# A change to a kernel

A Trainium2 kernel in raw Bass. Each change is traced through the code before it is run; then its result is given, and at the end why.

## The inputs

The reference program's inputs, by name, type and shape:

~~~text
x: float32 [32, 256, 128]
adj: float32 [32, 256, 256]
L0_gnn_w_se: float32 [3, 128]
L0_gnn_b_se: float32 [3]
L0_gnn_conv1_w: float32 [128, 128, 1]
L0_gnn_bn1_g: float32 [128]
L0_gnn_bn1_b: float32 [128]
L0_gnn_bn1_m: float32 [128]
L0_gnn_bn1_v: float32 [128]
L0_gnn_conv2_w: float32 [128, 128, 17]
L0_gnn_bn2_g: float32 [128]
L0_gnn_bn2_b: float32 [128]
L0_gnn_bn2_m: float32 [128]
L0_gnn_bn2_v: float32 [128]
L0_gnn_w_msg: float32 [128, 128]
L0_gnn_b_msg: float32 [128]
L0_gnn_w_ih: float32 [384, 256]
L0_gnn_b_ih: float32 [384]
L0_gnn_w_hh: float32 [384, 128]
L0_gnn_b_hh: float32 [384]
~~~

## The kernel

This version passes the check below. Parts that the changes do not touch are left out, as marked.

~~~python
from contextlib import ExitStack
import numpy as np
import concourse.bass as bass
from concourse import mybir
ALU = mybir.AluOpType
ACT = mybir.ActivationFunctionType
F32 = mybir.dt.float32
F32R = mybir.dt.float32r
P = 128
B = 32
N = 256
TAPS = 17
PAD = 8
EPS = 1e-5
GB = 8
NG = B // GB
C = GB * N
PH = 4
# ... lines 19 to 21 left out
CH = 512
NC = C // CH
MB = N // P
NB = CH // P
TG = TAPS // 4
SL = GB * J
QS = SL // NC
KIND = 16
Q = GB // 4
MW = P + 4
D2, D3, H3, F0, F1, F2, F3, E1, E3 = range(9)
NS = 9
# ... lines 34 to 41 left out
G1, G2, B1, B2, M1, M2, V1, V2, BIR, BIZ, BHR, BHZ, BHN, BIN = range(14)
KNM = 14
IDN = 15
NCST = IDN + P
ISD1, ISD2, SC1, SC2, SH1, SH2, TM1, TM2, BR, BZ, BH, NSC2 = range(12)
NVEC = 12
W1, HHR, HHZ, HHN, ICR, ICZ, ICN, IMR, IMZ, IMN = range(10)
NW = 10
NF = 2
SM = NF * P
SQH, SQL = 12, 13
def build(nc, xt_d, xn_d, adj_d, wsm_d, wm_d, wcv_d, cst_d, bmsg_d, out_d):
    with ExitStack() as ctx:
        def sb(name, shape, dt=F32):
            return ctx.enter_context(nc.sbuf_tensor(name, shape, dt))
        def sem(name):
            return ctx.enter_context(nc.semaphore(name))
        x = sb("x", [P, C])
        xs = sb("xs", [P, 2, CH])
        x_hi, x_lo = sb("x_hi", [P, C], F32R), sb("x_lo", [P, C], F32R)
        xn = sb("xn", [P, C // P, P])
        adj = sb("adj", [P, 2, 2, MB, N])
        H = sb("H", [P, PH, SL])
        EF = sb("EF", [P, 2, 10, QS])
        V_hi, V_lo = sb("V_hi", [P, NS, SL], F32R), sb("V_lo", [P, NS, SL], F32R)
# ... lines 67 to 69 left out
        w_hi, w_lo = w_hl[:, 0], w_hl[:, 1]
        wm = sb("wm", [P, MW])
        cst = sb("cst", [P, NCST])
        vec = sb("vec", [P, NVEC])
# ... lines 74 to 78 left out
        LR = sb("LR", [P, 2, N], F32R)
# ... lines 80 to 94 left out
        E_all = ef[:, 0:4 * SL].rearrange("p (c j) -> p c j", c=4)
        F_one = ef[:, 4 * SL:5 * SL]
        w_first = hn[:, 1, 0:SM]
        w_rest = adj[:, 1, :, :, :].rearrange("p b m n -> p (b m n)")[:, 0:(NW - NF) * P]
        taps = xn
        tapsum = [x[:, i * CH:(i + 1) * CH].rearrange("p (g o) -> p g o", g=TG) for i in range(4)]
        tapsum.append(hn[:, 0, :].rearrange("p (g o) -> p g o", g=TG))
        last_tap = z[:, 1, 0:P].rearrange("p (g o) -> p g o", g=1)
        bmsg = z[0:2, 1, P:P + MW]
        x_first = r
        bank = [ctx.enter_context(nc.psum_tensor(f"bank{i}", [P, CH], F32)) for i in range(8)]
        conv1_bank = bank[0]
        msg_bank = [bank[1], bank[7]]
        lr_bank = [bank[6], bank[1]]
        turn_bank = [bank[6], bank[6], bank[6], bank[0]]
        r_bank, z_bank, in_bank, hn_bank = bank[2], bank[3], bank[4], bank[5]
# ... lines 111 to 116 stand in the diff
        xn_loaded = [sem(f"xn_loaded{k}") for k in range(NC)]
        adj_loaded = [sem(f"adj_loaded{s}") for s in range(2)]
        out_stored = [sem(f"out_stored{k}") for k in range(NC)]
        cst_loaded, bias_loaded, taps_loaded = sem("cst_loaded"), sem("bias_loaded"), sem("taps_loaded")
        small_loaded = [sem("small_loaded0"), sem("small_loaded1")]
        wm_loaded = sem("wm_loaded")
        pconst_ready, eps_added, pool_step = sem("pconst_ready"), sem("eps_added"), sem("pool_step")
        vec_ready, setup_step = sem("vec_ready"), sem("setup_step")
        whi_ready, small_ready, gatesw_ready = sem("whi_ready"), sem("small_ready"), sem("gatesw_ready")
        tapsum_ready, cwhi_ready, cw_ready = sem("tapsum_ready"), sem("cwhi_ready"), sem("cw_ready")
        xhi_ready, x_ready = sem("xhi_ready"), sem("x_ready")
        conv1_done, h_ready = sem("conv1_done"), sem("h_ready")
        rows_step, rows_ready = sem("rows_step"), sem("rows_ready")
        lr_done, lr_ready = sem("lr_done"), sem("lr_ready")
        msg_done, msg_ready = sem("msg_done"), sem("msg_ready")
# ... lines 132 to 137 stand in the diff
        conv2_done, s_ready, prod_used = sem("conv2_done"), sem("s_ready"), sem("prod_used")
        t_step, t_ready, chi_ready, c_ready = sem("t_step"), sem("t_ready"), sem("chi_ready"), sem("c_ready")
        gx_done, rhn_done, in_done, z_done = sem("gx_done"), sem("rhn_done"), sem("in_done"), sem("z_done")
        r_ready, hn_ready, z_ready, n_ready = sem("r_ready"), sem("hn_ready"), sem("z_ready"), sem("n_ready")
        gated_ready, narg_ready, diff_ready, f_ready = (
            sem("gated_ready"), sem("narg_ready"), sem("diff_ready"), sem("f_ready"))
        shift_ready, act_out_ready = sem("shift_ready"), sem("act_out_ready")
        turn_done, y_ready = sem("turn_done"), sem("y_ready")
        stats_ready, mv_ready, rstd_ready, out_ready = (
            sem("stats_ready"), sem("mv_ready"), sem("rstd_ready"), sem("out_ready"))
        block = ctx.enter_context(nc.Block())
        def chunk(t, k):
            return t[:, k * CH:(k + 1) * CH]
# ... lines 151 to 154 left out
        def part(t, s, k):
            return t[:, s, k * QS:(k + 1) * QS]
# ... lines 157 to 164 left out
        def f32(ap):
            return ap.bitcast(F32)
        @block.sync
        def _(sp):
            def load_x(g, k):
                sp.dma_start(chunk(x, k), xt_d[g, :, k * CH:(k + 1) * CH]).then_inc(x_loaded[k], 16)
            def load_xs(g, k):
                sp.dma_start(xs[:, k % 2], xt_d[g, :, k * CH:(k + 1) * CH]).then_inc(xs_loaded[k % 2], 16)
# ... lines 173 to 175 left out
            def load_adj(g, pair):
                sp.dma_start(adj[:, pair % 2], adj_d[g, pair]).then_inc(adj_loaded[pair % 2], 16)
            def store(g, k, last=False):
                if not last:
                    sp.wait_ge(out_ready, 4 * g + k + 1)
                elif k == 1:
                    sp.wait_ge(act_out_ready, 1)
                else:
                    sp.wait_ge(out_ready, 4 * g + k + (1 if k == 0 else 0))
                sp.dma_start(out_d[g, :, NB * k:NB * k + NB, :],
                             xn[:, NB * k:NB * k + NB, :]).then_inc(out_stored[k], 16)
# ... lines 187 to 203 stand in the diff
            load_adj_late(0, 2)
            sp.wait_ge(sum23_ready, 1)
            for k in range(NC):
                load_x(0, k)
            load_adj_late(0, 3)
            sp.wait_ge(cw_ready, NP - 1)
            for k in range(NC):
                load_xn(0, k)
            with sp.Fori(0, NG - 1) as g:
                sp.wait_ge(t_ready, 4)
                for s in range(2):
                    sp.wait_ge(msg_done, 8 * g + 2 * s + 6)
                    load_xs(g + 1, s)
                    sp.wait_ge(a_ready, 8 * g + 2 * s + 6)
                    load_adj(g + 1, s)
                for k in range(NC):
                    if k < 2:
                        sp.wait_ge(msg_done, 8 * g + 2 * k + 10)
                        load_xs(g + 1, k + 2)
                    sp.wait_ge(diff_ready, 4 * g + k + 1)
# ... lines 224 to 228 left out
                for k in range(NC):
                    sp.wait_ge(out_stored[k], 16 * g + 16)
# ... lines 231 to 233 left out
            for k in range(NC):
                sp.wait_ge(out_stored[k], 16 * NG)
        @block.tensor
        def _(pe):
            def mm(out, lhs, rhs, start=False, stop=False):
                return nc.tensor.matmul(out, lhs, rhs, start=start, stop=stop, skip_group_check=True)
            def three(out, w_h, w_l, v_h, v_l, start, stop):
# ... lines 241 to 251 stand in the diff
                    pe.wait_ge(msg_ready, 8 * g + b - 1)
                out, k = both_blocks(msg_bank[b % 2]), b // 2
                src = x_first[:, k - 2] if first and k >= 2 else xs[:, k % 2]
                rows = bmsg_r[:, :].rearrange("p (o d) -> p o d", o=1).broadcast_to([P, MB, MW])
                mm(out, ones_r[:, :], rows, start=True)
                for mb in range(MB):
# ... lines 258 to 268 stand in the diff
                pe.wait_ge(lr_ready, 2 * g + q + 1)
                if q == 1:
                    pe.wait_ge(exp_ready, 8 * g + 4)
                for mb in range(MB):
                    for i in range(4):
                        rows = slice(32 * i, 32 * i + KIND)
                        last = mm(dist_bank[i][:, mb * N:(mb + 1) * N], LR[rows, 0, mb * P:(mb + 1) * P],
                                  LR[rows, 1, :], start=True, stop=True)
                        if mb == MB - 1:
                            last.then_inc(dist_done, 1)
            def gather(g, b, first):
# ... lines 280 to 289 stand in the diff
                    pe.wait_ge(m_ready, 4 * g + pair - 1)
                for mb in range(MB):
                    last = mm(nmp_bank[pair % 2][:, (b % 2) * N:(b % 2 + 1) * N], msg[:, b, mb, :],
                              A[b % 4][:, mb * N:(mb + 1) * N], start=(mb == 0), stop=(mb == MB - 1))
                last.then_inc(nmp_done, 1)
# ... lines 295 to 300 stand in the diff
                elif n == 3:
                    pe.wait_ge(vb_ready, 4 * g)
                if first and n == 6:
# ... lines 304 to 314 stand in the diff
                    if (n - 2) % 3 == 0:
                        pe.wait_ge(s_ready, 3 * g + (n - 2) // 3 + 1)
                    else:
                        pe.wait_ge(prod_used, 6 * g + (n - 2) - (n - 2) // 3)
                for t in range(TG + extra):
                    w = 4 * t if t == TG else (4 * t + f if f < 4 else TAPS + TG * (f - 4) + t)
                    vh, vl = (V[:, slot, :].rearrange("p (b j) -> p b j", b=GB)[:, :, t:t + NI]
                              for V in (V_hi, V_lo))
                    last = three(conv2_bank[n % 2][:, :], cw_hi[:, w, :], cw_lo[:, w, :], vh, vl, t == 0,
                                 t == TG + extra - 1)
                last.then_inc(conv2_done, 1)
# ... lines 326 to 340 stand in the diff
                        gather(g, n - 1, first)
            def gates(g, k, last):
                xk, mk, ck = ((chunk(a, k), chunk(b, k)) for a, b in ((x_hi, x_lo), (m_hi, m_lo), (c_hi, c_lo)))
                def part(out, w, v, start=False, stop=False):
                    return three(out[:, :], w_hi[:, w, :], w_lo[:, w, :], v[0], v[1], start, stop)
                if k >= 1:
                    pe.wait_ge(r_ready, 4 * g + k)
                part(r_bank, HHR, xk, start=True)
                if k >= 1:
                    pe.wait_ge(hn_ready, 4 * g + k)
                part(hn_bank, HHN, xk, start=True, stop=True)
# ... lines 352 to 369 stand in the diff
                part(in_bank, ICN, ck, stop=True).then_inc(in_done, 1)
# ... lines 371 to 377 stand in the diff
                elif k == NC - 1 and not last:
                    pe.wait_ge(h_ready, 4 * g + 8)
                for j in range(NB):
                    turned = nc.tensor.transpose(turn_bank[k][:, j * P:(j + 1) * P],
                                                 r[:, k % 2, j * P:(j + 1) * P], cst[:, IDN:IDN + P])
                turned.then_inc(turn_done, 1)
            def gru_stage(g, last):
                for k in range(NC):
                    gates(g, k, last)
# ... lines 387 to 407 stand in the diff
                gru_stage(g, False)
                mix_stage(g + 1, False)
            gru_stage(NG - 1, True)
        @block.scalar
        def _(act):
            def v(c):
                return vec[:, c:c + 1]
            def split_x(g, k, first):
                if first and k >= 2:
                    act.wait_ge(x_first_loaded[k - 2], 16)
                    src = x_first[:, k - 2]
                else:
                    act.wait_ge(xs_loaded[k % 2], 32 * g + 16 * (k // 2) + (16 if first else 0))
                    src = xs[:, k % 2]
# ... lines 422 to 430 stand in the diff
                act.wait_ge(msg_done, 8 * g + b + 1)
# ... lines 432 to 442 stand in the diff
                if b >= 4:
                    act.wait_ge(nmp_done, 8 * g + b - 3)
                nc.scalar.activation(A[b % 4], dist_bank[b % 4][:, :], ACT.Exp).then_inc(exp_ready, 1)
# ... lines 446 to 454 stand in the diff
            def slot_high(slot, src, n):
                act.wait_ge(slot_diff, n)
                nc.scalar.activation(V_hi[:, slot, :], src, ACT.Copy).then_inc(slot_hi, 1)
            def late_hi(g, k):
                act.wait_ge(ef_ready, 4 * g + k - 3)
                nc.scalar.activation(V_hi[:, F0:F3 + 1, k * QS:(k + 1) * QS], EF[:, k % 2, 4:8, :], ACT.Copy)
                nc.scalar.activation(V_hi[:, E1:E3 + 1, k * QS:(k + 1) * QS], odd_e(k), ACT.Copy).then_inc(vbhi_ready, 1)
            def shared(g, j, first):
# ... lines 463 to 465 left out
                if first:
                    act.wait_ge(*((cw_ready, 2), (slot_diff, 4), (slot_lo, 6))[j])
                src, dst = conv2_bank[(3 * j) % 2][:, :], (S_first if first else S_later)[j]
                nc.scalar.activation(dst, src, ACT.Identity,
                                     bias=(v(SH2) if j == 0 else 0.0), scale=v(SC2)).then_inc(s_ready, 1)
            def relu2(g, c):
                act.wait_ge(t_ready, 4 * g + c + 1)
# ... lines 473 to 485 stand in the diff
                    weights(g, 3)
                    taps_hi()
                    slot_high(F1, F_one, 3)
# ... lines 489 to 521 left out
                last.then_inc(act_out_ready, 1)
            def gru_stage(g, last):
# ... lines 524 to 530 stand in the diff
                    nc.scalar.activation(hn[:, k % 2, :], hn_bank[:, :], ACT.Identity, bias=v(BH),
# ... lines 532 to 579 stand in the diff
                mix_stage(g + 1, False)
            gru_stage(NG - 1, True)
        @block.gpsimd
        def _(pool):
            def rsqrt(dst, src, eps, n):
                shape = [P, dst.shape[1]]
                nc.gpsimd.tensor_tensor(dst, src, eps.broadcast_to(shape), ALU.add).then_inc(eps_added, 1)
                pool.wait_ge(eps_added, n)
                return nc.gpsimd.tensor_tensor(dst, dst, pconst[:, 2:3].broadcast_to(shape), ALU.pow)
            def pair(t, c):
                return t[:, c:c + 2]
            steps = [0]
            def step(dst, a, b, op):
                nc.gpsimd.tensor_tensor(dst, a, b, op).then_inc(pool_step, 1)
                steps[0] += 1
                pool.wait_ge(pool_step, steps[0])
# ... lines 596 to 598 left out
            pool.wait_ge(cst_loaded, 16)
            rsqrt(pair(vec, ISD1), pair(cst, V1), pconst[:, 0:1], 1).then_inc(eps_added, 1)
# ... lines 601 to 611 stand in the diff
                      4 * g + k + 3).then_inc(rstd_ready, 1)
            with pool.Fori(0, NG - 1) as g:
                for k in range(NC):
                    chunk_rstd(g, k)
            for k in range(NC):
                chunk_rstd(NG - 1, k)
                if k == 1:
                    pool.wait_ge(rstd_ready, 4 * (NG - 1) + k + 1)
                    part = slice(NB * k, NB * k + NB)
# ... lines 621 to 624 left out
        def _(dve):
            steps = [0]
            def step(ins):
                steps[0] += 1
                ins.then_inc(setup_step, 1)
                dve.wait_ge(setup_step, steps[0])
# ... lines 631 to 634 left out
            TT, TS, STT = nc.vector.tensor_tensor, nc.vector.tensor_scalar, nc.vector.scalar_tensor_tensor
            def setup_small():
                rows = H[:, :, :].rearrange("p c (b j) -> p (c b) j", b=GB)
                nc.vector.memset(rows[:, :, 0:JP], 0.0)
                nc.vector.memset(rows[:, :, JP + NI:J], 0.0)
                nc.vector.memset(f32(U[:, :, :, :, :]), 0.0)
                nc.vector.memset(f32(ones_r[:, :]), 0.0)
                step(nc.vector.memset(f32(bmsg_r[:, :]), 0.0))
                nc.vector.memset(f32(ones_r[0:2, :]), 1.0)
# ... lines 644 to 651 stand in the diff
                dve.wait_ge(cst_loaded, 16)
                STT(bmsg_r[0:2, :], f32(bmsg_r[0:2, :]), con(KNM, 2), bmsg, ALU.mult,
                    ALU.add).then_inc(small_ready, 1)
            def setup_bias():
                dve.wait_ge(vec_ready, 1)
                step(TS(v(NSC2), v(SC2), -1.0, None, ALU.mult))
            def setup_sum(i, a, b):
                t = taps[:, :, :].rearrange("p (g k) o -> p g k o", k=4)
# ... lines 660 to 665 stand in the diff
            def setup_sum_lo(s, n):
                dve.wait_ge(cwhi_ready, n)
                return TT(lo_sums[:, s], tapsum[s], f32(hi_sums[:, s]), ALU.subtract)
            def setup_last_tap_lo(n):
                dve.wait_ge(cwhi_ready, n)
                return TT(cw_lo[:, TAPS - 1:TAPS, :], last_tap, f32(cw_hi[:, TAPS - 1:TAPS, :]),
                          ALU.subtract)
            def setup_taps_lo(f, n):
                dve.wait_ge(cwhi_ready, n)
                dst, src, hi = (t[:, 0:TAPS - 1, :].rearrange("p (g k) o -> p g k o", k=4)[:, :, f]
                                for t in (cw_lo, taps, cw_hi))
                return TT(dst, src, f32(hi), ALU.subtract)
            def split_x(g, k, first):
                dve.wait_ge(xhi_ready, 4 * g + k + 1)
                src = x_first[:, k - 2] if first and k >= 2 else xs[:, k % 2]
                TT(chunk(x_lo, k), src, f32(chunk(x_hi, k)), ALU.subtract).then_inc(x_ready, 1)
            def shifted(a, n, q):
                flat = H[:, :, :].rearrange("p a b -> p (a b)")
                at = a * SL + q * QS + 1
                return flat[:, at:at + n * SL].rearrange("p (a b) -> p a b", a=n)[:, :, 0:QS]
            def early_differences(g, k):
# ... lines 687 to 696 stand in the diff
                TT(E_all[:, 0:2], H[:, 0:2, :], H[:, 2:4, :], ALU.subtract)
            def slots_e_high():
                flat = H[:, :, :].rearrange("p a b -> p (a b)")
                TT(E_all[:, 2:4], H[:, 2:4, :], flat[:, 1:2 * SL + 1].rearrange("p (a b) -> p a b", a=2),
                   ALU.subtract).then_inc(slot_diff, 1)
            def slot_f(c, used):
                dve.wait_ge(slot_lo if used else slot_diff, used or 1)
                nxt = E_all[:, c + 1] if c < 3 else ef[:, 1:SL + 1]
                TT(F_one, E_all[:, c], nxt, ALU.subtract).then_inc(slot_diff, 1)
            def slot_low(slot, src, n):
                dve.wait_ge(slot_hi, n)
                TT(V_lo[:, slot, :], src, f32(V_hi[:, slot, :]), ALU.subtract).then_inc(slot_lo, 1)
            def late_differences_e(g, k):
                cols = slice(k * QS, (k + 1) * QS)
                TT(EF[:, k % 2, 0:2, :], H[:, 0:2, cols], H[:, 2:4, cols], ALU.subtract)
                TT(EF[:, k % 2, 2:4, :], H[:, 2:4, cols], shifted(0, 2, k), ALU.subtract).then_inc(e_ready, 1)
            def late_differences_f(g, k):
# ... lines 714 to 716 left out
                TT(EF[:, k % 2, 4:7, :], EF[:, k % 2, 0:3, :], EF[:, k % 2, 1:4, :], ALU.subtract).then_inc(ef_ready, 1)
            def late_lo(g, k):
# ... lines 719 to 721 left out
                TT(V_lo[:, E1:E3 + 1, cols], odd_e(k), f32(V_hi[:, E1:E3 + 1, cols]),
                   ALU.subtract).then_inc(vb_ready, 1)
            def rows(g, q, first=False):
                dve.wait_ge(msg_ready, 8 * g + 4 * q + 4)
                if not first or q == 1:
                    dve.wait_ge(lr_done, 2 * g + q)
                s = S[:, q].rearrange("p m b c -> p (m b) c")[:, :, 0:3]
                s2 = s.rearrange("p e (o c) -> p e o c", o=1).broadcast_to([P, MB * 4, 2, 3])
                left, right = (U[:, i].rearrange("p m b k -> p (m b) k") for i in range(2))
                hi, lo = (left[:, :, c:c + 6].rearrange("p e (o c) -> p e o c", o=2) for c in (0, 6))
                twice = right[:, :, 0:12].rearrange("p e (o h c) -> p e o h c", o=2, h=2)
                at = 6 * g + 3 * q
                nc.vector.tensor_copy(hi, s2)
                TT(sq3[:, :, :], s, s, ALU.mult).then_inc(rows_step, 1)
                dve.wait_ge(rows_step, at + 1)
                TT(lo, s2, f32(hi), ALU.subtract)
                TS(twice[:, :, :, 0, :], f32(hi), 2.0, None, ALU.mult)
                TT(sq[:, :, :], sq3[:, :, 0:1], sq3[:, :, 1:2], ALU.add).then_inc(rows_step, 1)
                dve.wait_ge(rows_step, at + 2)
                TS(twice[:, :, :, 1, :], f32(lo), 2.0, None, ALU.mult)
                for dst in (sqn[:, :, :], left[:, :, SQH:SQH + 1], right[:, :, SQH + 2:SQH + 3]):
                    last = STT(dst, sq[:, :, :], -1.0, sq3[:, :, 2:3], ALU.mult, ALU.subtract)
                last.then_inc(rows_step, 1)
                dve.wait_ge(rows_step, at + 3)
                TT(left[:, :, SQL:SQL + 1], sqn[:, :, :], f32(left[:, :, SQH:SQH + 1]), ALU.subtract)
                TT(right[:, :, SQL + 2:SQL + 3], sqn[:, :, :], f32(right[:, :, SQH + 2:SQH + 3]),
                   ALU.subtract).then_inc(rows_ready, 1)
# ... lines 749 to 758 left out
            def product(g, j, side, first):
# ... lines 760 to 766 left out
                src, shr = conv2_bank[n % 2][:, :], (S_first if first else S_later)[j]
                STT(dst, grid(src), v(NSC2 if side else SC2), grid(shr), ALU.mult, ALU.add).then_inc(prod_used, 1)
            def conv_sum(g, c, first):
# ... lines 770 to 772 left out
                if c < 2:
                    TT(t, p1, t, ALU.add).then_inc(t_step, 1)
                    dve.wait_ge(t_step, 4 * g + 2 * c + 1)
                    TT(t, t, phase(x, c), ALU.add).then_inc(t_ready, 1)
                    TT(p1, p1, phase(x, c + 2), ALU.add).then_inc(t_step, 1)
                else:
                    dve.wait_ge(t_step, 4 * g + 2 * (c - 2) + 2)
                    TT(t, p1, t, ALU.subtract).then_inc(t_ready, 1)
            def conv_lo(g, c):
                dve.wait_ge(chi_ready, 4 * g + c + 1)
                STT(phase(c_lo, c), inner(c), 0.0, f32(phase(c_hi, c)), ALU.max, ALU.subtract).then_inc(c_ready, 1)
            def node_rows(k):
                return xn[:, NB * k:NB * k + NB, :]
            def residual(g, k):
                dve.wait_ge(turn_done, 4 * g + k + 1)
                dve.wait_ge(xn_loaded[k], 16 * g + 16)
                STT(node_rows(k), node_rows(k), 4.0, turn_bank[k][:, :].rearrange("p (a d) -> p a d", a=NB), ALU.mult,
                    ALU.add).then_inc(y_ready, 1)
            def norm_stats(g, k):
                dve.wait_ge(y_ready, 4 * g + k + 1)
# ... lines 793 to 805 left out
            def mix_stage(g, prev):
# ... lines 807 to 814 left out
                    late_differences_f(g, k)
                rows(g, 1, first)
                if first:
                    dve.wait_ge(va_ready, NC)
                    slots_e_low()
                    setup_sum_lo(1, 3).then_inc(cw_ready, 1)
                    slots_e_high()
                    setup_sum_lo(2, 4).then_inc(cw_ready, 1)
                    slot_f(0, 0)
                    mask(g, 0)
                    slot_low(E1, E_all[:, 1], 1)
                    setup_sum_lo(0, 5).then_inc(cw_ready, 1)
                else:
# ... lines 828 to 843 left out
                if first:
                    setup_sum_lo(3, 6).then_inc(sum23_ready, 1)
# ... lines 846 to 849 left out
                if first:
                    setup_taps_lo(0, 7).then_inc(cw_ready, 1)
                    slot_low(F1, F_one, 3)
                    setup_taps_lo(1, 7).then_inc(cw_ready, 1)
# ... lines 854 to 876 left out
                if first:
                    slot_low(F3, F_one, 6)
                    setup_taps_lo(2, 7).then_inc(cw_ready, 1)
# ... lines 880 to 883 left out
                if first:
                    setup_taps_lo(3, 7).then_inc(cw_ready, 1)
# ... lines 886 to 895 left out
            def gru_stage(g, last):
                for k in range(NC):
                    rk, zk, hk = r[:, k % 2, :], z[:, k % 2, :], hn[:, k % 2, :]
                    if not last and k == 0:
                        split_x(g + 1, 0, False)
                    if not last and k == 2:
                        rows(g + 1, 0)
                    dve.wait_ge(r_ready, 4 * g + k + 1)
                    dve.wait_ge(hn_ready, 4 * g + k + 1)
# ... lines 905 to 917 stand in the diff
                        late_differences_e(g + 1, k)
                    dve.wait_ge(diff_ready, 4 * g + k + 1)
                    dve.wait_ge(z_ready, 4 * g + k + 1)
                    STT(rk, zk, -1.0, rk, ALU.add, ALU.mult).then_inc(f_ready, 1)
# ... lines 922 to 928 left out
                    if not last:
                        if k < 2:
# ... lines 931 to 937 stand in the diff
                    norm_stats(g, NC - 1)
                    dve.wait_ge(stats_ready, 4 * g + NC)
                    norm_mean(NC - 1)
# ... lines 941 to 971 stand in the diff
                mix_stage(g + 1, g)
# ... lines 973 to 976 left out
    return negate, np.eye(P, dtype=np.float32)
# ... lines 978 to 1013 left out
~~~

## The check

Each version is built for the chip and then run in the instruction-level simulator with its race detector on. The run must end, and the outputs must be finite and agree with the reference within bounds. A version can fail by a data race, a semaphore race, a deadlock, NaN or inf, wrong values, a read of memory that it has not written, or a refusal by the build. The simulator fills memory that was never written with NaN and refuses most reads of bytes that still belong to an earlier tile.

## Change 1, to the kernel above

~~~diff
--- before.py
+++ after.py
@@ -111,6 +111,8 @@
         dist_bank = bank[2:6]
         nmp_bank = [bank[1], bank[0]]
         conv2_bank = [bank[6], bank[7]]
+        conv1_first_bank = [bank[0], bank[2], bank[3], bank[4]]
+        lr_first_bank = [bank[5], bank[0]]
         x_loaded = [sem(f"x_loaded{k}") for k in range(NC)]
         x_first_loaded = [sem(f"x_first_loaded{s}") for s in range(2)]
         xs_loaded = [sem(f"xs_loaded{s}") for s in range(2)]
@@ -132,6 +134,9 @@
         dist_done, exp_ready, a_ready = sem("dist_done"), sem("exp_ready"), sem("a_ready")
         nmp_done, mhi_ready, m_ready = sem("nmp_done"), sem("mhi_ready"), sem("m_ready")
         d_ready, vahi_ready, va_ready = sem("d_ready"), sem("vahi_ready"), sem("va_ready")
+        h3hi_ready, h3_ready = sem("h3hi_ready"), sem("h3_ready")
+        bn1_ready, pool_sums_ready, idn_loaded = sem("bn1_ready"), sem("pool_sums_ready"), sem("idn_loaded")
+        hhr_loaded = sem("hhr_loaded")
         e_ready, ef_ready, vbhi_ready, vb_ready = sem("e_ready"), sem("ef_ready"), sem("vbhi_ready"), sem("vb_ready")
         sum23_ready = sem("sum23_ready")
         slot_diff, slot_hi, slot_lo = sem("slot_diff"), sem("slot_hi"), sem("slot_lo")
@@ -187,17 +192,19 @@
             def load_adj_late(g, pair):
                 sp.wait_ge(a_ready, 8 * g + 2 * pair - 2)
                 load_adj(g, pair)
-            sp.dma_start(w_first, wsm_d[:, 0:SM]).then_inc(small_loaded[0], 16)
+            sp.dma_start(w_first[:, 0:P], wsm_d[:, 0:P]).then_inc(small_loaded[0], 16)
             load_xs(0, 0)
-            sp.dma_start(cst[:, :], cst_d[:, :]).then_inc(cst_loaded, 16)
+            sp.dma_start(cst[:, 0:IDN], cst_d[:, 0:IDN]).then_inc(cst_loaded, 16)
             load_xs(0, 1)
             sp.dma_start(wm[:, :], wm_d[:, :]).then_inc(wm_loaded, 16)
-            sp.dma_start(bmsg, bmsg_d[:, :]).then_inc(bias_loaded, 16)
             for k in (2, 3):
                 sp.dma_start(x_first[:, k - 2], xt_d[0, :, k * CH:(k + 1) * CH]).then_inc(x_first_loaded[k - 2], 16)
+            sp.dma_start(bmsg, bmsg_d[:, :]).then_inc(bias_loaded, 16)
             sp.dma_start(taps[:, :, :], wcv_d[:, 0:TAPS - 1, :]).then_inc(taps_loaded, 16)
             sp.dma_start(last_tap, wcv_d[:, TAPS - 1:TAPS, :]).then_inc(taps_loaded, 16)
+            sp.dma_start(cst[:, IDN:], cst_d[:, IDN:]).then_inc(idn_loaded, 16)
             load_adj(0, 0)
+            sp.dma_start(w_first[:, P:SM], wsm_d[:, P:SM]).then_inc(hhr_loaded, 16)
             sp.dma_start(w_rest, wsm_d[:, SM:]).then_inc(small_loaded[1], 16)
             sp.wait_ge(gatesw_ready, 1)
             load_adj(0, 1)
@@ -241,11 +248,12 @@
                 mm(out, w_h, v_h, start=start)
                 mm(out, w_h, v_l)
                 return mm(out, w_l, v_h, stop=stop)
-            def conv1(g, k):
+            def conv1(g, k, first=False):
                 pe.wait_ge(x_ready, 4 * g + k + 1)
-                if k >= 1:
+                if k >= 1 and not first:
                     pe.wait_ge(h_ready, 4 * g + k)
-                three(conv1_bank[:, :], w_hi[:, W1, :], w_lo[:, W1, :], chunk(x_hi, k), chunk(x_lo, k),
+                out = conv1_first_bank[k] if first else conv1_bank
+                three(out[:, :], w_hi[:, W1, :], w_lo[:, W1, :], chunk(x_hi, k), chunk(x_lo, k),
                       True, True).then_inc(conv1_done, 1)
             def messages(g, b, first=False):
                 if b >= 2:
@@ -258,11 +266,12 @@
                     at = (b % 2) * N + mb * P
                     last = mm(out[:, mb], src[:, at:at + P], wm[:, :], stop=(mb == MB - 1))
                 last.then_inc(msg_done, 1)
-            def turn_rows(g, q):
+            def turn_rows(g, q, first=False):
                 pe.wait_ge(rows_ready, 2 * g + q + 1)
+                out = (lr_first_bank if first else lr_bank)[q]
                 for i in range(2):
                     for mb in range(MB):
-                        last = nc.tensor.transpose(lr_bank[q][:, i * N + mb * P:i * N + (mb + 1) * P],
+                        last = nc.tensor.transpose(out[:, i * N + mb * P:i * N + (mb + 1) * P],
                                                    f32(U[:, i, mb]).rearrange("p b k -> p (b k)"), cst[:, IDN:IDN + P])
                 last.then_inc(lr_done, 1)
             def distances(g, q):
@@ -280,10 +289,10 @@
                 pair = b // 2
                 pe.wait_ge(a_ready, 8 * g + b + 1)
                 if b == 0:
-                    pe.wait_ge(lr_ready, 2 * g + 2)
+                    pe.wait_ge(lr_ready, 2 * g + (1 if first else 2))
                 elif b == 2:
                     if first:
-                        pe.wait_ge(h_ready, 4)
+                        pe.wait_ge(lr_ready, 2)
                     else:
                         pe.wait_ge(y_ready, 4 * g)
                 elif b % 2 == 0:
@@ -295,6 +304,8 @@
             def conv2(g, n, first):
                 slot, f, extra = PRODUCTS[n]
                 if n == 0:
+                    pe.wait_ge(h3_ready, 4 * g + 4)
+                elif n == 1:
                     pe.wait_ge(va_ready, 4 * g + 4)
                 if first and n >= 3:
                     pe.wait_ge(slot_lo, n - 2)
@@ -304,11 +315,8 @@
                     pe.wait_ge(sum23_ready, 1)
                 elif first:
                     pe.wait_ge(cw_ready, n + 1 if n < 6 else n)
-                if n == 0:
-                    if first:
-                        pe.wait_ge(lr_ready, 1)
-                    else:
-                        pe.wait_ge(y_ready, 4 * g - 1)
+                if n == 0 and not first:
+                    pe.wait_ge(y_ready, 4 * g - 1)
                 if n == 1:
                     pe.wait_ge(msg_ready, 8 * g + 8)
                 if n >= 2:
@@ -326,15 +334,22 @@
             def mix_stage(g, first):
                 for n in range(NP):
                     conv2(g, n, first)
-                    if n == 0:
-                        if not first:
-                            turn(g - 1, NC - 1, False)
-                            pe.wait_ge(z_ready, 4 * g)
-                            pe.wait_ge(hn_ready, 4 * g)
-                            pe.wait_ge(narg_ready, 4 * g)
+                    if n == 0 and first:
+                        pe.wait_ge(idn_loaded, 16)
+                        turn_rows(0, 0, True)
+                        messages(0, 6, True)
+                        messages(0, 7, True)
+                        distances(0, 0)
+                    elif n == 0:
+                        turn(g - 1, NC - 1, False)
+                        pe.wait_ge(z_ready, 4 * g)
+                        pe.wait_ge(hn_ready, 4 * g)
+                        pe.wait_ge(narg_ready, 4 * g)
                         distances(g, 0)
                         pe.wait_ge(msg_ready, 8 * g + 7)
                         turn_rows(g, 1)
+                    if n == 1 and first:
+                        turn_rows(0, 1, True)
                     if n == 3:
                         distances(g, 1)
                     if n >= 1:
@@ -352,18 +367,22 @@
                 if k >= 1:
                     pe.wait_ge(z_ready, 4 * g + k)
                 part(z_bank, HHZ, xk, start=True).then_inc(gx_done, 1)
-                if k == 2 and not last:
-                    pe.wait_ge(y_ready, 4 * g + 1)
+                if k == NC - 1 and not last:
+                    pe.wait_ge(y_ready, 4 * g + 2)
                     turn_rows(g + 1, 0)
                 if k == 0:
                     pe.wait_ge(m_ready, 4 * g + 4)
                 part(r_bank, IMR, mk)
                 if k >= 1:
                     part(r_bank, ICR, ck, stop=True).then_inc(rhn_done, 1)
+                if k == NC - 1 and not last:
+                    conv1(g + 1, k)
                 part(z_bank, IMZ, mk)
                 if k >= 1:
                     pe.wait_ge(narg_ready, 4 * g + k)
                 part(in_bank, IMN, mk, start=True)
+                if k < NC - 1 and not last:
+                    conv1(g + 1, k)
                 if k == 0:
                     pe.wait_ge(c_ready, 4 * g + 4)
                     part(r_bank, ICR, ck, stop=True).then_inc(rhn_done, 1)
@@ -371,7 +390,7 @@
                 part(z_bank, ICZ, ck, stop=True).then_inc(z_done, 1)
             def turn(g, k, last):
                 pe.wait_ge(f_ready, 4 * g + k + 1)
-                if k == 1 and not last:
+                if k == 2 and not last:
                     pe.wait_ge(lr_ready, 2 * g + 3)
                 elif k in (1, 2):
                     pe.wait_ge(y_ready, 4 * g + k)
@@ -387,21 +406,17 @@
                     if k >= 1:
                         turn(g, k - 1, last)
                     if not last:
-                        conv1(g + 1, k)
                         messages(g + 1, 2 * k)
                         messages(g + 1, 2 * k + 1)
                 if last:
                     turn(g, NC - 1, last)
             pe.wait_ge(small_ready, 1)
             for k in range(NC):
-                conv1(0, k)
-                if k == 0:
-                    pe.wait_ge(wm_loaded, 16)
-                    pe.wait_ge(small_ready, 2)
-                if k == NC - 1:
-                    turn_rows(0, 0)
-                messages(0, 2 * k, True)
-                messages(0, 2 * k + 1, True)
+                conv1(0, k, True)
+            pe.wait_ge(wm_loaded, 16)
+            pe.wait_ge(small_ready, 2)
+            for b in range(6):
+                messages(0, b, True)
             mix_stage(0, True)
             pe.wait_ge(gatesw_ready, 1)
             with pe.Fori(0, NG - 1) as g:
@@ -422,9 +437,9 @@
                 if not first:
                     act.wait_ge(gx_done, 4 * g + k - 3)
                 nc.scalar.activation(chunk(x_hi, k), src, ACT.Copy).then_inc(xhi_ready, 1)
-            def relu1(g, k):
+            def relu1(g, k, first=False):
                 act.wait_ge(conv1_done, 4 * g + k + 1)
-                src = conv1_bank[:, :].rearrange("p (b c i) -> p b c i", b=2, c=PH)
+                src = (conv1_first_bank[k] if first else conv1_bank)[:, :].rearrange("p (b c i) -> p b c i", b=2, c=PH)
                 dst = H[:, :, :].rearrange("p c (b j) -> p b c j", b=GB)[:, 2 * k:2 * k + 2, :, JP:JP + NI]
                 nc.scalar.activation(dst, src, ACT.Relu, bias=v(SH1), scale=v(SC1)).then_inc(h_ready, 1)
             def message(g, b):
@@ -432,11 +447,12 @@
                 out = both_blocks(msg_bank[b % 2])
                 nc.scalar.activation(msg[:, b], out[:, :, 0:P], ACT.Relu)
                 nc.scalar.activation(S[:, b // 4, :, b % 4, :], out[:, :, P:MW], ACT.Copy).then_inc(msg_ready, 1)
-            def operands(g, q):
+            def operands(g, q, first=False):
                 act.wait_ge(lr_done, 2 * g + q + 1)
                 if q == 1:
                     act.wait_ge(dist_done, 8 * g + 4)
-                nc.scalar.activation(LR[:, :, :], lr_bank[q][:, :].rearrange("p (i n) -> p i n", i=2),
+                src = (lr_first_bank if first else lr_bank)[q]
+                nc.scalar.activation(LR[:, :, :], src[:, :].rearrange("p (i n) -> p i n", i=2),
                                      ACT.Copy).then_inc(lr_ready, 1)
             def weights(g, b):
                 act.wait_ge(dist_done, 8 * g + b + 1)
@@ -446,9 +462,10 @@
             def sums_hi(g, pair):
                 act.wait_ge(nmp_done, 8 * g + 2 * pair + 2)
                 nc.scalar.activation(chunk(m_hi, pair), nmp_bank[pair % 2][:, :], ACT.Copy).then_inc(mhi_ready, 1)
-            def early_hi(g, k):
+            def h3_hi(g, k):
                 act.wait_ge(h_ready, 4 * g + k + 1)
-                nc.scalar.activation(part(V_hi, H3, k), part(H, 3, k), ACT.Copy)
+                nc.scalar.activation(part(V_hi, H3, k), part(H, 3, k), ACT.Copy).then_inc(h3hi_ready, 1)
+            def d_hi(g, k):
                 act.wait_ge(d_ready, 4 * g + k + 1)
                 nc.scalar.activation(V_hi[:, D2:D3 + 1, k * QS:(k + 1) * QS], EF[:, k % 2, 8:10, :],
                                      ACT.Copy).then_inc(vahi_ready, 1)
@@ -473,13 +490,15 @@
                 nc.scalar.activation(phase(c_hi, c), inner(c), ACT.Relu).then_inc(chi_ready, 1)
             def mix_stage(g, first):
                 if first:
-                    slot_high(E1, E_all[:, 1], 1)
                     shared(g, 0, first)
+                    message(0, 6)
+                    message(0, 7)
                     weights(g, 0)
                     sum_hi(0)
                     weights(g, 1)
                     sum_hi(3)
-                    operands(g, 1)
+                    operands(g, 1, True)
+                    slot_high(E1, E_all[:, 1], 1)
                     weights(g, 2)
                     gates_hi()
                     slot_high(F0, F_one, 2)
@@ -524,7 +543,7 @@
                 for k in range(NC):
                     if not last:
                         split_x(g + 1, k, False)
-                        if k == 2:
+                        if k == NC - 1:
                             operands(g + 1, 0)
                     act.wait_ge(rhn_done, 4 * g + k + 1)
                     nc.scalar.activation(r[:, k % 2, :], r_bank[:, :], ACT.Tanh, bias=v(BR), scale=0.5).then_inc(r_ready, 1)
@@ -532,48 +551,65 @@
                                          scale=0.5).then_inc(hn_ready, 1)
                     if not last and k in (1, 2):
                         late_hi(g + 1, k - 1)
+                    if not last:
+                        relu1(g + 1, k)
+                        h3_hi(g + 1, k)
                     act.wait_ge(z_done, 4 * g + k + 1)
                     nc.scalar.activation(z[:, k % 2, :], z_bank[:, :], ACT.Tanh, bias=v(BZ), scale=0.5).then_inc(z_ready, 1)
-                    if not last:
-                        relu1(g + 1, k)
                     act.wait_ge(narg_ready, 4 * g + k + 1)
                     nc.scalar.activation(hn[:, k % 2, :], hn[:, k % 2, :], ACT.Tanh,
                                          bias=cst[:, BIN:BIN + 1]).then_inc(n_ready, 1)
                     if not last:
                         message(g + 1, 2 * k)
-                        early_hi(g + 1, k)
+                        d_hi(g + 1, k)
                         message(g + 1, 2 * k + 1)
                 if last:
                     normalise_one(1)
             act.wait_ge(small_loaded[0], 16)
-            nc.scalar.activation(w_hi[:, 0:NF, :], w_first.rearrange("p (a b) -> p a b", b=P),
-                                 ACT.Copy).then_inc(whi_ready, 1)
+            nc.scalar.activation(w_hi[:, 0, :], w_first[:, 0:P], ACT.Copy).then_inc(whi_ready, 1)
             for k in range(NC):
                 split_x(0, k, True)
-            act.wait_ge(vec_ready, 1)
+                if k == 2:
+                    act.wait_ge(bn1_ready, 1)
+                    relu1(0, 0, True)
             sums = cw_hi[:, TAPS:, :].rearrange("p (s g) o -> p s g o", g=TG)
             def sum_hi(s):
                 nc.scalar.activation(sums[:, s], tapsum[s], ACT.Copy).then_inc(cwhi_ready, 1)
             def taps_hi():
                 nc.scalar.activation(cw_hi[:, 0:TAPS - 1, :], taps[:, :, :], ACT.Copy).then_inc(cwhi_ready, 1)
             def gates_hi():
+                act.wait_ge(hhr_loaded, 16)
+                nc.scalar.activation(w_hi[:, 1:NF, :], w_first[:, P:SM].rearrange("p (a b) -> p a b", b=P), ACT.Copy)
                 act.wait_ge(small_loaded[1], 16)
                 nc.scalar.activation(w_hi[:, NF:, :], w_rest.rearrange("p (a b) -> p a b", b=P),
                                      ACT.Copy).then_inc(whi_ready, 1)
-            for k in range(NC):
-                relu1(0, k)
-                if k == NC - 1:
-                    operands(0, 0)
-                message(0, 2 * k)
-                early_hi(0, k)
-                message(0, 2 * k + 1)
+            relu1(0, 1, True)
+            h3_hi(0, 0)
+            message(0, 0)
+            relu1(0, 2, True)
+            h3_hi(0, 1)
+            d_hi(0, 0)
+            message(0, 1)
+            relu1(0, 3, True)
+            h3_hi(0, 2)
+            d_hi(0, 1)
+            h3_hi(0, 3)
+            message(0, 2)
+            message(0, 3)
             act.wait_ge(taps_loaded, 32)
             nc.scalar.activation(cw_hi[:, TAPS - 1:TAPS, :], last_tap, ACT.Copy).then_inc(cwhi_ready, 1)
+            d_hi(0, 2)
+            message(0, 4)
             act.wait_ge(tapsum_ready, 1)
             sum_hi(4)
-            act.wait_ge(tapsum_ready, 3)
+            message(0, 5)
+            d_hi(0, 3)
+            act.wait_ge(pool_sums_ready, 1)
             sum_hi(1)
+            act.wait_ge(pool_sums_ready, 2)
             sum_hi(2)
+            act.wait_ge(vec_ready, 1)
+            operands(0, 0, True)
             mix_stage(0, True)
             with act.Fori(0, NG - 1) as g:
                 gru_stage(g, False)
@@ -601,11 +637,16 @@
             pool.wait_ge(eps_added, 2)
             step(pair(vec, SC1), pair(vec, ISD1), pair(cst, G1), ALU.mult)
             step(pair(vec, TM1), pair(vec, SC1), pair(cst, M1), ALU.mult)
-            step(pair(vec, SH1), pair(cst, B1), pair(vec, TM1), ALU.subtract)
+            nc.gpsimd.tensor_tensor(pair(vec, SH1), pair(cst, B1), pair(vec, TM1), ALU.subtract).then_inc(bn1_ready, 1)
+            pool.wait_ge(bn1_ready, 1)
             half_c = pconst[:, 3:4]
             step(pair(vec, TM1), pair(cst, BIR), pair(cst, BHR), ALU.add)
             step(pair(vec, BR), pair(vec, TM1), half_c.broadcast_to([P, 2]), ALU.mult)
             nc.gpsimd.tensor_tensor(vec[:, BH:BH + 1], cst[:, BHN:BHN + 1], half_c, ALU.mult).then_inc(vec_ready, 1)
+            pool.wait_ge(taps_loaded, 32)
+            t = taps[:, :, :].rearrange("p (g k) o -> p g k o", k=4)
+            for i, a, b in ((1, 0, 2), (2, 1, 3)):
+                nc.gpsimd.tensor_tensor(tapsum[i], t[:, :, a, :], t[:, :, b, :], ALU.add).then_inc(pool_sums_ready, 1)
             def chunk_rstd(g, k):
                 pool.wait_ge(mv_ready, 4 * g + k + 1)
                 rsqrt(rstd[:, NB * k:NB * k + NB], mv[:, NB * k:NB * k + NB, 1], pconst[:, 1:2],
@@ -644,8 +685,7 @@
                 nc.vector.memset(f32(U[:, 0, :, :, SQH + 2:SQL + 3]), 1.0)
                 step(nc.vector.memset(f32(U[:, 1, :, :, SQH:SQL + 1]), 1.0))
                 dve.wait_ge(whi_ready, 1)
-                TT(w_lo[:, 0:NF, :], w_first.rearrange("p (a b) -> p a b", b=P), f32(w_hi[:, 0:NF, :]),
-                   ALU.subtract).then_inc(small_ready, 1)
+                TT(w_lo[:, 0, :], w_first[:, 0:P], f32(w_hi[:, 0, :]), ALU.subtract).then_inc(small_ready, 1)
             def setup_messages():
                 dve.wait_ge(bias_loaded, 16)
                 step(nc.vector.tensor_copy(bmsg_r[0:2, :], bmsg))
@@ -660,6 +700,8 @@
                 return TT(tapsum[i], t[:, :, a, :], t[:, :, b, :], ALU.add)
             def setup_gates_lo():
                 dve.wait_ge(whi_ready, 2)
+                TT(w_lo[:, 1:NF, :], w_first[:, P:SM].rearrange("p (a b) -> p a b", b=P), f32(w_hi[:, 1:NF, :]),
+                   ALU.subtract)
                 TT(w_lo[:, NF:, :], w_rest.rearrange("p (a b) -> p a b", b=P), f32(w_hi[:, NF:, :]),
                    ALU.subtract).then_inc(gatesw_ready, 1)
             lo_sums, hi_sums = (c[:, TAPS:, :].rearrange("p (s g) o -> p s g o", g=TG) for c in (cw_lo, cw_hi))
@@ -687,10 +729,12 @@
                 dve.wait_ge(h_ready, 4 * g + k + 1)
                 TT(EF[:, k % 2, 8, :], part(H, 2, k), part(H, 3, k), ALU.subtract)
                 TT(EF[:, k % 2, 9, :], part(H, 3, k), shifted(0, 1, k)[:, 0], ALU.subtract).then_inc(d_ready, 1)
-            def early_lo(g, k):
+            def h3_lo(g, k):
+                dve.wait_ge(h3hi_ready, 4 * g + k + 1)
+                TT(part(V_lo, H3, k), part(H, 3, k), f32(part(V_hi, H3, k)), ALU.subtract).then_inc(h3_ready, 1)
+            def d_lo(g, k):
                 cols = slice(k * QS, (k + 1) * QS)
                 dve.wait_ge(vahi_ready, 4 * g + k + 1)
-                TT(part(V_lo, H3, k), part(H, 3, k), f32(part(V_hi, H3, k)), ALU.subtract)
                 TT(V_lo[:, D2:D3 + 1, cols], EF[:, k % 2, 8:10, :], f32(V_hi[:, D2:D3 + 1, cols]),
                    ALU.subtract).then_inc(va_ready, 1)
             def slots_e_low():
@@ -905,13 +949,17 @@
                     STT(hk, rk, 1.0, hk, ALU.add, ALU.mult).then_inc(gated_ready, 1)
                     if not last and k in (1, 2):
                         late_lo(g + 1, k - 1)
+                    if not last and k == NC - 1:
+                        early_differences(g + 1, k)
+                        h3_lo(g + 1, k)
                     dve.wait_ge(gated_ready, 4 * g + k + 1)
                     dve.wait_ge(in_done, 4 * g + k + 1)
                     TT(hk, hk, in_bank[:, :], ALU.add).then_inc(narg_ready, 1)
                     if k >= 1:
                         residual(g, k - 1)
-                    if not last:
+                    if not last and k < NC - 1:
                         early_differences(g + 1, k)
+                        h3_lo(g + 1, k)
                     dve.wait_ge(n_ready, 4 * g + k + 1)
                     TT(rk, chunk(x, k), hk, ALU.subtract).then_inc(diff_ready, 1)
                     if not last and k < 2:
@@ -931,7 +979,7 @@
                             late_differences_f(g + 1, k)
                         if k < NC - 1:
                             split_x(g + 1, k + 1, False)
-                        early_lo(g + 1, k)
+                        d_lo(g + 1, k)
                 if last:
                     residual(g, NC - 1)
                     norm_mean(NC - 2)
@@ -941,31 +989,31 @@
                     for k in range(2, NC):
                         normalise(g, k)
             setup_small()
-            split_x(0, 0, True)
-            split_x(0, 1, True)
+            for k in range(NC):
+                split_x(0, k, True)
+            early_differences(0, 0)
+            h3_lo(0, 0)
             setup_messages()
-            split_x(0, 2, True)
-            split_x(0, 3, True)
-            early_differences(0, 0)
-            setup_bias()
             early_differences(0, 1)
-            early_lo(0, 0)
-            rows(0, 0, True)
+            h3_lo(0, 1)
+            d_lo(0, 0)
+            d_lo(0, 1)
+            dve.wait_ge(va_ready, 1)
+            early_differences(0, 2)
+            h3_lo(0, 2)
             dve.wait_ge(taps_loaded, 32)
             setup_sum(0, 0, 1)
-            dve.wait_ge(va_ready, 1)
-            early_differences(0, 2)
-            early_lo(0, 1)
+            step(setup_sum(3, 2, 3))
+            TT(tapsum[4], tapsum[0], tapsum[3], ALU.add).then_inc(tapsum_ready, 1)
+            h3_lo(0, 3)
+            d_lo(0, 2)
             dve.wait_ge(va_ready, 2)
             early_differences(0, 3)
-            early_lo(0, 2)
-            step(setup_sum(3, 2, 3))
-            TT(tapsum[4], tapsum[0], tapsum[3], ALU.add).then_inc(tapsum_ready, 1)
-            early_lo(0, 3)
             setup_last_tap_lo(1)
             setup_sum_lo(4, 2).then_inc(cw_ready, 1)
-            setup_sum(1, 0, 2).then_inc(tapsum_ready, 1)
-            setup_sum(2, 1, 3).then_inc(tapsum_ready, 1)
+            rows(0, 0, True)
+            setup_bias()
+            d_lo(0, 3)
             mix_stage(0, None)
             with dve.Fori(0, NG - 1) as g:
                 gru_stage(g, False)
~~~

### Trace

1. Hunks in order.
- Banks: adds `conv1_first_bank` = banks 0, 2, 3, 4 and `lr_first_bank` = banks 5, 0.
- Semaphores: adds h3hi_ready, h3_ready, bn1_ready, pool_sums_ready, idn_loaded and hhr_loaded.
- SP: splits `w_first` and `cst` into two DMAs each and moves bmsg later.
- PE helpers: conv1 and turn_rows get first-pass banks; gather's lr_ready waits and conv2's n=0/n=1 waits change.
- PE mix_stage: the first pass now issues turn_rows(0,0), messages 6 and 7 and distances(0,0) after conv2 n=0, and turn_rows(0,1) after n=1.
- PE gates, turn and prologue: conv1 moves inside gates, turn_rows moves to k=3, and the prologue sends only messages 0 to 5.
- ACT: relu1 and operands read first-pass banks; early_hi splits into h3_hi and d_hi. The prologue is reordered with messages 0 to 5, and mix_stage now starts `shared(g, 0, first)`, `message(0, 6)`, `message(0, 7)`. The E1 slot_high moves after operands.
- Pool: signals bn1_ready and computes tapsum 1 and 2.
- DVE: early_lo splits into h3_lo and d_lo; the prologue and gru order change.

2. Split loads. ACT's first copy reads `w_first[:, 0:P]` after small_loaded[0] reaches 16. The second part is read in gates_hi after `act.wait_ge(hhr_loaded, 16)`, and by DVE after whi_ready 2. Constants 0 to 14 are under cst_loaded. The identity starts at column 15 and is first read by turn_rows(0,0), after `pe.wait_ge(idn_loaded, 16)`. Each read has its load ahead of it.

3. Pool sums. Does anything read tapsum[1] or [2] early? Pool waits taps_loaded 32. ACT waits pool_sums_ready 1, then 2. DVE's `setup_sum_lo(1, 3)` waits cwhi_ready 3, which sum_hi(1) raises. The cwhi_ready count is last tap 1, sum 4 → 2, sum 1 → 3, sum 2 → 4, which matches the DVE arguments. Both operands are SBUF, so Pool may take them. The bn1_ready wait also stands before relu1's scale and bias reads. Closed.

4. First-pass PSUM. conv1 writes banks 0, 2, 3, 4, while messages use 7 and 1, so there is no overlap. distances(0,0) writes banks 2 to 5 after lr_ready 1, whose increment is on operands(0,0), later on ACT's FIFO than relu1 0 to 3. Bank 0 is rewritten by turn_rows(0,1) after relu1(0,0), which is implied by the earlier h3_ready 4 wait. The gather for pair 1 into bank 0 waits lr_ready 2. No conflict is seen.

5. Prologue progress.
- ACT splits x 0 to 2, then waits bn1_ready and conv1_done 1. PE needs small_ready 1 and x_ready 1, both reachable from DVE.
- DVE's split_x(0,3) waits xhi_ready 4, which comes after relu1(0,0).
- early_differences(0,0) waits h_ready 1. h3_lo(0,0) waits h3hi_ready 1, issued by ACT before message(0,0).
- setup_messages then raises small_ready to 2, and PE sends messages 0 to 5.
- d_hi(0,1) needs d_ready 2, which DVE gives after setup_messages. d_hi(0,2) needs d_ready 3, given after d_lo 0 and 1 and va_ready 1.
- d_lo(0,2) needs vahi_ready 3, reached once the taps load. early_differences(0,3) gives d_ready 4.

EF slots are reused only after va_ready 1 and 2. At its end ACT has raised msg_ready to exactly 6. The DVE prologue's `setup_sum_lo(4, 2).then_inc(cw_ready, 1)` has raised cw_ready to exactly 1. DVE's rows(0,0) waits msg_ready 4, which is met.

6. Entry to mix. PE's conv2 n=0 needs h3_ready 4 and `cw_ready` 1, both met. PE issues turn_rows(0,0) after rows_ready 1, so lr_done becomes 1 and ACT's operands(0,0) runs. PE's messages(0,6) waits msg_ready 5 and messages(0,7) waits 6; both run, giving msg_done 8. distances(0,0) follows lr_ready 1. PE then stands at conv2 n=1, which needs cw_ready 2 and msg_ready 8.

7. ACT in mix: is `shared(g, 0, first)` free to run before messages 6 and 7? Its printed line is `act.wait_ge(*((cw_ready, 2), (slot_diff, 4), (slot_lo, 6))[j])`. With j = 0 that is cw_ready at least 2, not 1. The second increment is needed. The printed cw_ready increments are sum 4 (prologue), then in mix_stage sum 1, sum 2, sum 0 and taps 0 to 3. These total 8, and every helper call carrying them is printed. The next one is `setup_sum_lo(1, 3).then_inc(cw_ready, 1)`.

8. DVE in mix. Before `setup_sum_lo(1, 3)` stands `rows(g, 1, first)`, whose first line is `dve.wait_ge(msg_ready, 8 * g + 4 * q + 4)`. With g = 0 and q = 1 that is msg_ready 8. Values 7 and 8 come only from ACT's message(0,6) and message(0,7), which are issued after shared(0,0). So ACT waits for cw_ready 2 (present 1), DVE waits for msg_ready 8 (present 6), and PE waits for both. Before the change all eight messages ran in ACT's prologue, so rows(0,1) could go on. Lines 807 to 814 are left out, but the diff does not touch them. For them to break the cycle they would have to raise cw_ready as well, and conv2's counts (n+1, sum 1 second) leave no room for that.

9. Could another engine raise either semaphore? msg_ready is incremented only in ACT's message and cw_ready only on DVE. SP waits a_ready and sum23_ready later; Pool waits mv_ready. The cycle is closed.

10. Remaining places, briefly. With slot_high E1 moved after operands(0,1), slot_low(E1) would need turn_rows(0,1) on PE, which depends on nothing after slot_low. That would proceed by itself. In the gru part, conv1 inside gates waits x_ready, which DVE gives one chunk ahead, and h_ready 4g+k, which relu1 now gives before z. It is not reached.

11. Weighing. The ACT/DVE cycle in the first mix stage is met on every schedule, since it depends on program order alone. No race or unwritten read was found ahead of it. The forecast is that the run stops with ACT at cw_ready 2 and DVE at msg_ready 8: a deadlock.

Verdict before the run: it deadlocks (chance of passing: 4 in 100).

### Result

The version deadlocked.

~~~text
DeadlockException: Deadlock detected!
simulate(): machine quiescent with 15 timeline(s) still parked — deadlock:
  Core 0: DVE waits for ACT, ACT waits for DVE.
  The program has branches, so an instruction said to be still to come may never run.
  Core 0: DVE is stuck at I-1653 (EventSemaphore, just before kernel.py:778): msg_ready (Sem144) is 
~~~

## Trying a fix

Steps 7 and 8 found this. The message parks DVE on `msg_ready`, the `rows(0, 1)` wait for 8 with 6 present, and ACT on DVE, the `cw_ready` 2 wait in `shared`. Messages 6 and 7 must precede `shared(g, 0, first)`.

~~~diff
--- before.py
+++ after.py
@@ -491,7 +491,7 @@
             def mix_stage(g, first):
                 if first:
-                    shared(g, 0, first)
                     message(0, 6)
                     message(0, 7)
+                    shared(g, 0, first)
                     weights(g, 0)
                     sum_hi(0)
~~~

PE issues messages 6 and 7 without needing `s_ready`, so ACT can raise `msg_ready` to 8. DVE then passes `rows(0, 1)` and raises `cw_ready` to 2, which releases `shared`. No count changes, and `conv2` needs `s_ready` only from n = 2. The remaining risk is a second fault behind the deadlock: `w_first` is now held until `gates_hi`, and the places of `S_first` are not printed. Chance of passing: 77 in 100.

The patched version passed the check.

The run confirms that the patch cures the fault; it was not run on a chip. It adds no extra order and gives up no part of the change: with DVE's order as it stands, `shared` could not finish before messages 6 and 7 anyway. Moving `setup_sum_lo(1, 3)` with its increment ahead of DVE's `rows(0, 1)` would also open this ring, so the try's "must precede" holds only while DVE's order is kept. The printed part of the message names `msg_ready` and the two engines; the counts 8 and 6 and ACT's wait for `cw_ready` come from the trace. The forecast's "`w_first` is now held until `gates_hi`" fits only `w_first[:, P:SM]`, which `setup_gates_lo` reads still later.

## Why change 1 failed

The rule comes from the code: each engine runs its own stream in order, and a wait whose increment sits behind another wait in a ring never ends. The passing kernel was protected because ACT's prologue ran all eight messages, so `rows(0, 1)` had its count before `shared` was reached. A chip would hang too: the Trainium skill's page on debugging hangs names an unsatisfiable set of semaphore waits as a cause.

The trace in hindsight. The forecast was right, and steps 7 and 8 decided it; both hold. They assume that the left-out DVE lines ahead of the cycle raise no `cw_ready`; the deadlock, and the pass once the messages alone were moved, bear that out. The doubts closed in steps 2 to 5 lie in lines that the patched version leaves alone, and its passing run reported nothing there. Step 10 judged the GRU part without its being reached; the patched version ran it and passed. That settles nothing about the chip.

To carry over. When a change moves calls that raise a semaphore to a later place in their engine's stream, list every wait that now stands ahead of them on that engine, and check that the increment each wait needs does not itself depend on the moved calls, directly or through other engines.
